# A change to a kernel

A Trainium2 kernel in raw Bass. Each change is traced through the code before it is run; then its result is given, and at the end why.

## The inputs

From the reference program:

~~~python
kernel_name = 'mk_hybrid_d1_jaxref_r8_5a811f'
~~~

The reference program's inputs, by name, type and shape:

~~~text
L0_attn_a_u: float32 [16, 256, 128]
L0_attn_a_w_in: float32 [128, 384]
L0_attn_a_b_in: float32 [384]
L0_attn_a_sf_w: float32 [384, 3]
L0_attn_a_sf_b: float32 [384]
L0_attn_a_f_w1: float32 [3, 64]
L0_attn_a_f_b1: float32 [64]
L0_attn_a_freq1: float32 [64]
L0_attn_a_f_w2: float32 [64, 64]
L0_attn_a_f_b2: float32 [64]
L0_attn_a_freq2: float32 [64]
L0_attn_a_f_w3: float32 [64, 64]
L0_attn_a_f_b3: float32 [64]
L0_attn_a_freq3: float32 [64]
L0_attn_a_f_wout: float32 [64, 128]
L0_attn_a_filt_bias: float32 [128]
L0_attn_a_w_out: float32 [128, 128]
L0_attn_a_b_out: float32 [128]
L0_attn_b_w_attn: float32 [128, 384]
L0_attn_b_w_proj: float32 [128, 128]
L0_ffn_gate_w: float32 [128, 8]
L0_ffn_sh_gate: float32 [128, 256]
L0_ffn_sh_up: float32 [128, 256]
L0_ffn_sh_down: float32 [256, 128]
L0_ffn_rt_gate: float32 [8, 128, 256]
L0_ffn_rt_up: float32 [8, 128, 256]
L0_ffn_rt_down: float32 [8, 256, 128]
~~~

## The kernel

This version passes the check below. Parts that the changes do not touch are left out, as marked.

~~~python
from contextlib import ExitStack
import numpy as np
import concourse.bass as bass
from concourse import mybir
F32 = mybir.dt.float32
BF16 = mybir.dt.bfloat16
I32 = mybir.dt.int32
U32 = mybir.dt.uint32
ALU = mybir.AluOpType
ACT = mybir.ActivationFunctionType
AX = mybir.AxisListType
P = 128
B, L, D = 16, 256, 128
TILES = B * L // P
PAIR = 4
PAIRS = TILES // PAIR
PT = PAIR * P
NF = 512
TAU = NF // P
SB = L // P
FB = NF // 2 // P
ORDER = 64
E = 8
# ... lines 24 to 26 left out
RING = 4
RT = -(-(TILES + E - 1) // RING) * RING
# ... lines 29 to 34 left out
ROUND = 1.5 * 2.0 ** 23
TWO_PI_HI = 6.28125
TWO_PI_LO = 2 * np.pi - TWO_PI_HI
PI_BELOW = 3.1415925
def packed(columns):
    at, where = 0, {}
# ... lines 41 to 51 left out
FILTER, FILTER_N = packed([("f_w2", ORDER), ("f_w3", ORDER), ("f_wout", D), ("f_vectors", 6)])
def shape_constants():
# ... lines 54 to 58 left out
    decay = np.exp(-t[:, None] * rates[None]) + 0.05
# ... lines 60 to 63 left out
    dft = np.stack([cos, sin], 1)
# ... lines 65 to 78 left out
def wait(eng, sem, value):
    if not isinstance(value, int) or value > 0:
        eng.wait_ge(sem, value)
def hybrid_block(nc, x, weights, filter_weights, f_w1, filt_bias, b_out, rt_gate, rt_up, rt_down,
                 tables, positions, out, phases=4):
    with ExitStack() as ctx:
# ... lines 85 to 88 left out
        bank = [ctx.enter_context(nc.psum_tensor(f"bank{i}", [P, 512], F32)) for i in range(8)]
# ... lines 90 to 102 left out
        decay = table("decay", "p (t d) -> p t d", t=TAU)
        dft = table("dft", "p (t c f) -> p t c f", t=TAU, c=2)
# ... lines 105 to 109 left out
        taps = weight("taps", "p (g k) -> p g k", g=3)
        b_in_sb, sf_b_sb = weight("b_in"), weight("sf_b")
        shared_gate, shared_up = weight("sh_gate"), weight("sh_up")
        shared_down = weight("sh_down", "p (i d) -> p i d", i=IB)
        f_w2_sb, f_w3_sb, f_wout_sb, f_vec = (filter_sb[:, a:b] for a, b in FILTER.values())
        positions_sb = sb("positions_sb", [3, NF])
        f_w1_sb = sb("f_w1_sb", [3, ORDER])
        filt_bias_row = sb("filt_bias_row", [1, D])
# ... lines 118 to 133 left out
        x_loaded = [sem(f"x_loaded{n}") for n in range(3)]
        filter_loaded = sem("filter_loaded")
        tables_loaded = [sem(f"tables_loaded{n}") for n in range(3)]
        weights_loaded = sem("weights_loaded")
# ... lines 138 to 141 left out
        class Norm:
            def __init__(self, name, n):
# ... lines 144 to 151 left out
                self.copied = sem(f"{name}_copied")
# ... lines 153 to 156 left out
        def norm_stats(dve, ln, k, added=None):
            n = ln.n
            if added is not None:
                dve.wait_ge(added, k + 1)
            wait(dve, ln.aggr, k)
            hold_vector(dve)
            for j in range(n):
                dve.bn_stats(stats[:, j, :], residual[:, bass.ds(k * n + j, 1), :]).then_inc(ln.bn, 1)
            dve.wait_ge(ln.bn, n * (k + 1))
            wait(dve, ln.normed, n * k)
            hold_vector(dve)
            for j in range(n):
                last = dve.bn_aggr(step_stats[:, j, :], stats[:, j, :])
            last.then_inc(ln.aggr, 1)
        def norm_rstd(pool, ln, k):
            n = ln.n
            pool.wait_ge(ln.aggr, k + 1)
            pool.tensor_tensor(step_rstd[:, 0:n], step_stats[:, 0:n, 1], eps_tile[:, 0:n], ALU.add).then_inc(ln.eps, 1)
            pool.wait_ge(ln.eps, k + 1)
            pool.tensor_tensor(step_rstd[:, 0:n], step_rstd[:, 0:n], neg_half[:, 0:n], ALU.pow).then_inc(ln.rstd, 1)
        def norm_apply(dve, ln, k):
            n = ln.n
            dve.wait_ge(ln.rstd, k + 1)
            wait(dve, ln.turned, k)
            for j in range(n):
                t = bass.ds(k * n + j, 1)
                dve.tensor_scalar(normed[:, j, :], residual[:, t, :], step_stats[:, j, 0:1], step_rstd[:, j:j + 1],
                                  ALU.subtract, ALU.mult).then_inc(ln.normed, 1)
        def keep_stats(dve, ln, tiles, k, added):
            at = k * tiles
# ... lines 187 to 189 left out
            for j in range(tiles):
                dve.bn_stats(stats[:, j, :], residual[:, bass.ds(at + j, 1), :]).then_inc(ln.bn, 1)
# ... lines 192 to 200 left out
        def norm_turn(pe, ln, k, into):
            n = ln.n
            pe.wait_ge(ln.normed, n * (k + 1))
            wait(pe, ln.copied, k)
# ... lines 205 to 207 left out
        ln_c = Norm("conv_ln", PAIR)
        spectrum = sb("spectrum", [P, 3, FB, D])
        filter_h = sb("filter_h", [ORDER, NF])
        filter_a = sb("filter_a", [ORDER, NF])
        filter_r = sb("filter_r", [ORDER, NF])
        filter_k = sb("filter_k", [P, TAU, D])
        conv_bias = sb("conv_bias", [P, 3])
        conv_edge = sb("conv_edge", [P, 3, 2])
        edge_tmp = sb("edge_tmp", [P, 3, 2])
# ... lines 217 to 222 left out
        flt = sem("flt")
        flt_pe = sem("flt_pe")
        flt_act = sem("flt_act")
        edges_made = sem("edges_made")
# ... lines 227 to 233 left out
        c_value_copied = sem("c_value_copied")
# ... lines 235 to 264 left out
        cmp_e = sb("cmp_e", [P, RT, E - 1])
        tile_expert_f = sb("tile_expert_f", [P, RT])
        tile_expert = sb("tile_expert", [P, RT], I32)
# ... lines 268 to 270 left out
        row_in = sb("row_in", [P, RING, D])
        row_in_t = sb("row_in_t", [P, RING, P])
        row_silu = sb("row_silu", [P, RING, I])
        row_act = sb("row_act", [P, RING, I])
        row_act_t = sb("row_act_t", [P, RING, IB, P])
        row_out = sb("row_out", [P, RING, D])
        normed_all = wide[:]
        class Experts:
            def __init__(self, name, stat_steps):
# ... lines 280 to 294 left out
                self.row_in = [s(f"row_in{r}") for r in range(RING)]
# ... lines 296 to 301 left out
                self.act_copied = s("act_copied")
                self.row_down = s("row_down")
                self.row_out = s("row_out")
                self.row_stored = [s(f"row_stored{r}") for r in range(RING)]
# ... lines 306 to 314 stand in the diff
            steps = n_items // ring
            last_whole = steps - 1 - -(-most // ring)
            def body(i, limit=None):
                for r in range(ring):
                    for lead, part in parts:
                        if limit is None or ring * i + r + lead < limit:
                            part(i + (r + lead) // ring, (r + lead) % ring)
            body(0)
            with eng.Fori(1, last_whole + 1) as i:
# ... lines 324 to 329 stand in the diff
        qk = silu_sh
        q_by_head = prod[:].rearrange("p (r a) (b t) -> p r (a b) t", r=2, b=2)
        v_aug = sb("v_aug", [P, 2, AT, HEADS, HC])
        scores_odd = sb("scores_odd", [P, AT * HEADS * P])
# ... lines 334 to 370 left out
        filter_loads = [(filter_sb[:], filter_weights), (positions_sb[:], positions), (f_w1_sb[:], f_w1),
                        (filt_bias_row[:], filt_bias.rearrange("(a d) -> a d", a=1))]
        table_parts = (0, TABLES["decay"][1], TABLES["inverse_dft"][1], TABLES_N)
# ... lines 374 to 377 left out
        def routed_io(sp, m):
            def load(i, r):
                wait(sp, m.row_turned, RING * i + r - RING + 1)
                sp.dma_start(row_in[:, r, :], sorted_rows[bass.ds((RING * i + r) * P, P), :]
                             ).then_inc(m.row_in[r], 16)
            sp.wait_ge(m.sent, 16 * TILES)
# ... lines 384 to 389 stand in the diff
            a, b = table_parts[1:3]
            sp.dma_start(tables_sb[:, a:b], tables[:, a:b]).then_inc(tables_loaded[1], 16)
            for dst, src in expert_loads:
                sp.dma_start(dst, src).then_inc(loaded_experts, 16)
            sp.wait_ge(const_made, 7)
            sp.dma_start(sorted_rows.rearrange("(t p) d -> p t d", p=P),
                         zeros[:, 0:D].unsqueeze(1).to_broadcast([P, RT, D])).then_inc(zero_rows_stored, 16)
            if phases >= 2:
                routed_io(sp, moe[0])
            if phases >= 4:
                routed_io(sp, moe[1])
            if phases in (1, 3):
                sp.wait_ge(c_added if phases == 1 else a_added, PAIRS if phases == 1 else B)
            for k in range(PAIRS):
                if phases in (2, 4):
                    sp.wait_ge(moe[phases // 2 - 1].summed, k + 1)
                sp.dma_start(out_v[:, k * PAIR:(k + 1) * PAIR, :], residual[:, k * PAIR:(k + 1) * PAIR, :]
                             ).then_inc(stored, 16)
            sp.wait_ge(stored, 16 * PAIRS)
            sp.wait_ge(zero_rows_stored, 16)
            sp.wait_ge(loaded_experts, 16 * len(expert_loads))
            sp.wait_ge(tables_loaded[2], 16)
# ... lines 412 to 417 left out
        def fetch_rows(pool, m):
            for r in range(RING):
                pool.wait_ge(m.row_stored[r], 16 * (RT // RING))
# ... lines 421 to 424 left out
        def experts_pool(pool, m):
            pool.wait_ge(m.ln.kept, m.stat_steps)
            pool.tensor_tensor(rstd[:], mean_var[:, :, 1], eps_tile[:], ALU.add).then_inc(m.ln.eps, 1)
# ... lines 428 to 432 left out
        def _(pool):
# ... lines 434 to 437 left out
            pool.memset(v_aug[:], 0.0).then_inc(const_made, 1)
            pool.memset(state[:], 0.0).then_inc(const_made, 1)
            pool.memset(eps_tile[:], LN_EPS).then_inc(const_made, 1)
            pool.wait_ge(const_made, 7)
# ... lines 442 to 447 stand in the diff
                pool.tensor_tensor(spect_y[:, 0, :], prod[:, 0, :], prod[:, 1, :], ALU.subtract).then_inc(c_spect, 1)
                pool.wait_ge(c_prod, 4 * k + 4)
                pool.tensor_tensor(spect_y[:, 1, :], prod[:, 2, :], prod[:, 3, :], ALU.add).then_inc(c_spect, 1)
            def out_bias(k):
                pool.wait_ge(ln_c.normed, PAIR * (k + 1))
                here = residual[:, bass.ds(k * PAIR, PAIR), :]
# ... lines 454 to 469 stand in the diff
            if phases < 3:
                return
            def clear_future(t):
                def part(i, r):
                    b = 2 * i + r
                    for n in range(2):
                        pool.wait_ge(a_copied, 4 * b + 2 * t + n + 1)
                        wait(pool, a_cleared, 4 * b + 2 * t + n - 3)
                        hold_gpsimd(pool, 2 * t + n)
                        s = scores[r][:, t, (2 * n + 1) * GROUPS:(2 * n + 2) * GROUPS, :]
                        pool.affine_select(out=s, in_=s, compare_op=ALU.is_ge, fill=0.0, base=0,
                                           pattern=[[0, GROUPS], [1, P]], channel_multiplier=-1).then_inc(a_cleared, 1)
                return part
            pipelined(pool, [(4, lambda i, r: norm_rstd(pool, ln_a, 2 * i + r)), (2, clear_future(0)),
# ... lines 484 to 487 left out
        def mm(pe, out_, lhsT, rhs, start=True, stop=True, **kw):
            return pe.matmul(out_, lhsT, rhs, start=start, stop=stop, **kw)
        def experts_pe(pe, m):
            def turn(i, r):
                k = 2 * i + r
                pe.wait_ge(m.ln.normed, PAIR * (k + 1))
                wait(pe, m.ln.copied, k - 1)
# ... lines 495 to 497 left out
            def gate(i, r):
                k = 2 * i + r
                pe.wait_ge(m.ln.copied, k + 1)
                for j in range(PAIR):
                    last = mm(pe, bank[1][:, bass.ds((k * PAIR + j) * E, E)], normed_t[:, j * P:(j + 1) * P],
                              gate_sb)
                last.then_inc(m.logits, 1)
            pipelined(pe, [(1, turn), (0, gate)], PAIRS, 2)
            pe.wait_ge(m.route, 7)
            all_chosen = chosen_b[:].rearrange("p t e -> p (t e)")
            mm(pe, bank[2][:, 0:TILES * E], before_b[:], all_chosen)
            mm(pe, bank[3][:, 0:TILES * E], ones_b[:], all_chosen).then_inc(m.counted, 1)
            def up(i, r):
                k = 2 * i + r
                pe.wait_ge(m.kept, k + 1)
                for b in range(IB):
                    wait(pe, m.act, IB * (k - 1) + b + 1)
                    mm(pe, bank[4 + b][:], shared_gate[:, b * P:(b + 1) * P], normed_all[:, bass.ds(k * PT, PT)])
                    mm(pe, bank[6 + b][:], shared_up[:, b * P:(b + 1) * P], normed_all[:, bass.ds(k * PT, PT)]
                       ).then_inc(m.up, 1)
            def down(i, r):
# ... lines 519 to 521 left out
                for j in range(PAIR):
                    for b in range(IB):
                        last = mm(pe, bank[1][:, j * P:(j + 1) * P], act_sh[:, r, b, j * P:(j + 1) * P],
# ... lines 525 to 527 left out
            pipelined(pe, [(1, up), (0, down)], PAIRS, 2)
# ... lines 529 to 531 left out
            def expert_of(i, r):
                return pe.value_load(tile_expert[0:1, bass.ds(RING * i + r, 1)], min_val=0, max_val=E - 1)
            def expert_columns(e, at, n):
                return experts[:, bass.ds(e * WE + at, n)]
# ... lines 536 to 538 left out
            def row_up(i, r):
                e = up_expert[0]
                pe.wait_ge(m.row_copied, RING * i + r + 1)
                mm(pe, bank[2 + r][:], row_in_t[:, r, :], expert_columns(e, 0, 2 * I)).then_inc(m.row_up, 1)
            def act_turn(i, r):
                pe.wait_ge(m.row_act, RING * i + r + 1)
# ... lines 545 to 547 left out
            def row_down(i, r):
                e = expert_of(i, r)
                pe.wait_ge(m.act_copied, RING * i + r + 1)
                wait(pe, m.row_out, RING * i + r)
                for b in range(IB):
                    last = mm(pe, bank[7][:, 0:D], row_act_t[:, r, b, :], expert_columns(e, 2 * I + b * D, D),
                              start=(b == 0), stop=(b == IB - 1))
                last.then_inc(m.row_down, 1)
            pe.wait_ge(m.route, 8)
            pe.wait_ge(m.added, PAIRS)
# ... lines 558 to 592 stand in the diff
            def forward(k):
                pe.wait_ge(c_value_copied, k + 1)
                wait(pe, c_prod, 4 * k)
                v = value_t[:].rearrange("p (b s) d -> p s b d", s=SB)
                for c in range(2):
                    for f in range(FB):
                        o = bank[4 + c][:, f * 2 * D:(f + 1) * 2 * D].rearrange("p (b d) -> p b d", b=2)
                        for s in range(SB):
                            last = mm(pe, o, dft[:, s, c, f * P:(f + 1) * P], v[:, s, :, :],
                                      start=(s == 0), stop=(s == SB - 1))
                    last.then_inc(c_forward, 1)
            def inverse(k):
                pe.wait_ge(c_spect, 2 * k + 2)
                wait(pe, c_gated, k)
                y = spect_y[:].rearrange("p c (f b d) -> p c f b d", f=FB, b=2)
                for b in range(2):
                    for c in range(2):
                        for f in range(FB):
                            last = mm(pe, bank[6][:, b * L:(b + 1) * L], y[:, c, f, b, :], inverse_dft[:, c, f, :],
                                      start=(c == 0 and f == 0), stop=(c == 1 and f == FB - 1))
                last.then_inc(c_inverse, 1)
            def project_out(k):
                pe.wait_ge(c_gated, k + 1)
                wait(pe, c_added, k)
                for j in range(PAIR):
                    last = mm(pe, bank[7][:, j * P:(j + 1) * P], gated[:, j * P:(j + 1) * P], w_out_sb)
                last.then_inc(c_out, 1)
# ... lines 620 to 645 stand in the diff
            pe.wait_ge(const_made, 9)
            pe.wait_ge(tables_loaded[2], 16)
            experts_pe(pe, moe[0])
            if phases < 3:
# ... lines 650 to 653 left out
            def att_project(i, r):
                b = 2 * i + r
                pe.wait_ge(ln_a.copied, b + 1)
                wait(pe, a_relu, b)
                mm(pe, bank[1][:, 0:L], w_attn_sb[:, 0:D], normed_t[:, 0:L])
                mm(pe, bank[1][:, L:2 * L], w_attn_sb[:, D:2 * D], normed_t[:, 0:L]).then_inc(a_proj, 1)
                for t in range(AT):
                    last = mm(pe, bank[0][:, t * D:(t + 1) * D], normed_t[:, t * P:(t + 1) * P],
# ... lines 662 to 668 left out
            def att_scores(t):
                def part(i, r):
                    b = 2 * i + r
                    pe.wait_ge(a_by_head, b + 1)
                    for g in range(GROUPS):
                        wait(pe, a_copied if g % 2 else a_masked, 4 * b + 2 * t + g // 2)
                        rows_g = slice(32 * g, 32 * g + 32)
                        mm(pe, bank[4 + g % 2][:].rearrange("p (h q) -> p h q", h=GROUPS),
                           qk[rows_g, r, L + t * P:L + (t + 1) * P], q_by_head[rows_g, r, :, t * P:(t + 1) * P]
                           ).then_inc(a_score, 1)
                return part
            def att_state(i, r):
# ... lines 681 to 683 left out
                mm(pe, bank[3][:, 2 * P:2 * P + HEADS * HV].rearrange("p (h e) -> p h e", e=HV), k_tok[:],
# ... lines 685 to 702 left out
            def att_y_back(t):
                def part(i, r):
                    b = 2 * i + r
                    pe.wait_ge(a_y_rows, b + 1)
                    wait(pe, a_y, 2 * b + t)
                    for g in range(GROUPS):
                        last = pe.transpose(bank[2][:, g * P:(g + 1) * P], y_rows[:, t, g, :], ident)
                    last.then_inc(a_y_back, 1)
# ... lines 711 to 734 left out
        def experts_act(act, m):
            def keep(i, r):
# ... lines 737 to 740 left out
                copy(act, normed_t[:], bank[2 * r][:]).then_inc(m.ln.copied, 1)
            pipelined(act, [(0, keep)], PAIRS, 2)
# ... lines 743 to 746 left out
            with act.Fori(0, PAIRS) as k:
# ... lines 748 to 751 left out
            def row_copy(i, r):
                act.wait_ge(m.row_turned, RING * i + r + 1)
                wait(act, m.row_up, RING * i + r - RING + 1)
                copy(act, row_in_t[:, r, :], bank[0][:, 0:P]).then_inc(m.row_copied, 1)
            def row_silu_(i, r):
                act.wait_ge(m.row_up, RING * i + r + 1)
                wait(act, m.row_act, RING * i + r - RING + 1)
                act.activation(row_silu[:, r, :], bank[2 + r][:, 0:I], ACT.Silu).then_inc(m.row_silu, 1)
            def act_copy(i, r):
                act.wait_ge(m.act_turned, RING * i + r + 1)
                wait(act, m.row_down, RING * i + r - RING + 1)
                copy(act, row_act_t[:, r, :, :].rearrange("p b t -> p (b t)"), bank[6][:, 0:I]
                     ).then_inc(m.act_copied, 1)
            def row_store(i, r):
                act.wait_ge(m.row_out, RING * i + r + 1)
                act.dma_start(sorted_out[bass.ds((RING * i + r) * P, P), :], row_out[:, r, :]
                              ).then_inc(m.row_stored[r], 16)
# ... lines 769 to 775 stand in the diff
            act.dma_start(b_out_all[:], b_out.rearrange("(a d) -> a d", a=1).to_broadcast([P, D])
# ... lines 777 to 785 stand in the diff
                copy(act, normed_t[:], bank[0][:]).then_inc(ln_c.copied, 1)
            def copy_value(k):
                act.wait_ge(c_value_turned, k + 1)
                wait(act, c_forward, 2 * k)
                copy(act, value_t[:].rearrange("p j d -> p (j d)"), bank[0][:]).then_inc(c_value_copied, 1)
            def tap2(k):
                act.wait_ge(c_proj, k + 1)
                for g in range(3):
                    if g:
                        wait(act, c_value, k)
                        dst = conv_xv[:, g - 1, :]
                    else:
# ... lines 798 to 811 stand in the diff
            if phases < 3:
                return
            def att_normed(i, r):
                b = 2 * i + r
                act.wait_ge(ln_a.turned, b + 1)
                wait(act, a_vproj, b)
                copy(act, normed_t[:, 0:L], bank[0][:, 0:L]).then_inc(ln_a.copied, 1)
# ... lines 819 to 845 left out
            def att_scores_copy(t):
                def part(i, r):
                    b = 2 * i + r
                    for n in range(2):
                        g = 2 * n + 1
                        act.wait_ge(a_score, AT * GROUPS * b + t * GROUPS + g + 1)
                        wait(act, a_y_mm, b - 1)
                        copy(act, scores[r][:, t, g * GROUPS:(g + 1) * GROUPS, :].rearrange("p h q -> p (h q)"),
                             bank[5][:]).then_inc(a_copied, 1)
# ... lines 855 to 872 left out
        def experts_dve(dve, m):
            dve.wait_ge(m.ln.rstd, 1)
            def apply_kept(i, r):
                k = 2 * i + r
                wait(dve, m.ln.turned, k - 1)
                for j in range(PAIR):
                    t = bass.ds(k * PAIR + j, 1)
                    dve.tensor_scalar(normed_of[r][:, j, :], residual[:, t, :], mean_var[:, t, 0], rstd[:, t],
                                      ALU.subtract, ALU.mult).then_inc(m.ln.normed, 1)
# ... lines 882 to 888 left out
            def then(ins):
                step[0] += 1
                ins.then_inc(m.route, 1)
# ... lines 892 to 901 left out
        def route_rest(dve, m, step, then, bc):
            dve.wait_ge(m.counted, 1)
            tmp = sem_steps
            def t2(ins):
                tmp[1] += 1
                ins.then_inc(tmp[0], 1)
# ... lines 908 to 930 left out
            t2(dve.tensor_tensor(best[:], rstd[:], score[:], ALU.mult))
            if m is moe[0]:
                dve.wait_ge(zero_rows_stored, 16)
        def experts_main(dve, m):
            def gate_up(i, r):
                k = 2 * i + r
                for b in range(IB):
                    dve.wait_ge(m.silu, IB * k + b + 1)
                    wait(dve, m.down, k - 1)
                    dve.tensor_tensor(act_sh[:, r, b, :], silu_sh[:, b, :], bank[6 + b][:], ALU.mult
                                      ).then_inc(m.act, 1)
            def add_shared(i, r):
# ... lines 943 to 945 left out
                dve.tensor_tensor(here, here, bank[1][:].rearrange("p (j d) -> p j d", j=PAIR), ALU.add
                                  ).then_inc(m.added, 1)
            def scale_rows(i, r):
                k = 2 * i + r
                for j in range(PAIR):
                    t = bass.ds(k * PAIR + j, 1)
                    dve.tensor_scalar(rows[:, t, :], residual[:, t, :], mean_var[:, t, 0], best[:, t],
                                      ALU.subtract, ALU.mult).then_inc(m.rows, 1)
# ... lines 954 to 956 left out
            pipelined(dve, [(3, scale_rows), (1, gate_up), (0, add_shared_after)], PAIRS, 2)
            def row_gate_up(i, r):
                dve.wait_ge(m.row_silu, RING * i + r + 1)
                wait(dve, m.act_turned, RING * i + r - RING + 1)
                dve.tensor_tensor(row_act[:, r, :], row_silu[:, r, :], bank[2 + r][:, I:2 * I], ALU.mult).then_inc(m.row_act, 1)
            def row_result(i, r):
                dve.wait_ge(m.row_down, RING * i + r + 1)
                wait(dve, m.row_stored[r], 16 * i)
                dve.tensor_copy(row_out[:, r, :], bank[7][:, 0:D]).then_inc(m.row_out, 1)
            pipelined(dve, [(2, row_gate_up), (0, row_result)])
        def add_routed(dve, m, k, n):
            dve.wait_ge(m.back, 16 * TILES)
            here, got = (a[:, bass.ds(k * n, n), :] for a in (residual, rows))
            dve.tensor_tensor(here, here, got, ALU.add).then_inc(m.summed, 1)
# ... lines 971 to 1024 stand in the diff
                for g in range(3):
                    dve.wait_ge(c_tap2, 3 * k + g + 1)
                    dst = seqs(conv_xv[:, g - 1, :] if g else gates[:, bass.ds(k * PT, PT)])
                    src = seqs(bank[1 + g][:])
                    dve.tensor_tensor(dst[:, :, 0:2], dst[:, :, 0:2],
                                      conv_edge[:, g, :].unsqueeze(1).to_broadcast([P, 2, 2]), ALU.add
                                      ).then_inc(c_edge, 1)
                    dve.wait_ge(c_edge, 3 * k + g + 1)
                    dve.scalar_tensor_tensor(dst[:, :, 1:L], src[:, :, 0:L - 1], taps[:, g, 1:2], dst[:, :, 1:L],
                                             ALU.mult, ALU.add).then_inc(c_tap1, 1)
                    dve.wait_ge(c_tap1, 3 * k + g + 1)
                    dve.scalar_tensor_tensor(dst[:, :, 2:L], src[:, :, 0:L - 2], taps[:, g, 0:1], dst[:, :, 2:L],
                                             ALU.mult, ALU.add).then_inc(c_conv, 1)
                dve.wait_ge(c_conv, 3 * k + 3)
                wait(dve, c_value_turned, k)
                dve.tensor_tensor(value_c[:], conv_xv[:, 0, :], conv_xv[:, 1, :], ALU.mult).then_inc(c_value, 1)
            def products(k):
                wait(dve, c_spect, 2 * k)
                for n, (c, part) in enumerate(((0, 0), (1, 1), (1, 2), (0, 1))):
                    dve.wait_ge(c_forward, 2 * k + c + 1)
                    dve.tensor_tensor(
                        prod[:, n, :].rearrange("p (f b d) -> p f b d", f=FB, b=2),
                        bank[4 + c][:].rearrange("p (f b d) -> p f b d", f=FB, b=2),
                        spectrum[:, part, :, :].unsqueeze(2).to_broadcast([P, FB, 2, D]), ALU.mult).then_inc(c_prod, 1)
            def gate(k):
                dve.wait_ge(c_inverse, k + 1)
                wait(dve, c_out, k)
                dve.tensor_tensor(gated[:], bank[6][:], gates[:, bass.ds(k * PT, PT)], ALU.mult).then_inc(c_gated, 1)
            def add_conv(k):
                dve.wait_ge(c_out, k + 1)
                dve.wait_ge(c_bias, k + 1)
                here = residual[:, bass.ds(k * PAIR, PAIR), :]
                dve.tensor_tensor(here, here, bank[7][:].rearrange("p (j d) -> p j d", j=PAIR), ALU.add
# ... lines 1058 to 1090 stand in the diff
            dve.wait_ge(tables_loaded[2], 16)
            dve.wait_ge(const_made, 9)
            def experts_vector(m):
                route_rest(dve, m, *experts_dve(dve, m))
# ... lines 1095 to 1097 left out
            if phases < 3:
                with dve.Fori(0, PAIRS) as k:
                    add_routed(dve, moe[0], k, PAIR)
                return
            def att_in(i, r):
                b = 2 * i + r
                add_routed(dve, moe[0], b, AT)
                norm_stats(dve, ln_a, b, moe[0].summed)
            def att_feature_sum(i, r):
# ... lines 1107 to 1109 left out
                dve.scalar_tensor_tensor(qk[:, r, :], att_exp, 1.0, att_relu, ALU.min, ALU.add).then_inc(a_qk, 1)
            def att_mask(t):
                def part(i, r):
                    b = 2 * i + r
                    for n in range(2):
                        g = 2 * n
                        dve.wait_ge(a_score, AT * GROUPS * b + t * GROUPS + g + 1)
                        wait(dve, a_y_mm, b - 1)
                        dve.tensor_tensor(scores[r][:, t, g * GROUPS:(g + 1) * GROUPS, :],
                                          bank[4][:].rearrange("p (h q) -> p h q", h=GROUPS),
                                          causal.unsqueeze(1).to_broadcast([P, GROUPS, P]), ALU.mult
                                          ).then_inc(a_masked, 1)
                return part
            def att_state(i, r):
# ... lines 1124 to 1126 left out
                dve.tensor_tensor(state[:, r, :, 0:HV],
                                  bank[3][:, 2 * P:2 * P + HEADS * HV].rearrange("p (h e) -> p h e", e=HV),
                                  own_head.rearrange("p (h e) -> p h e", e=HV), ALU.mult).then_inc(a_state, 1)
            def att_divide(t):
                def part(i, r):
                    b = 2 * i + r
                    dve.wait_ge(a_y_back, 2 * b + t + 1)
                    y = bank[2][:].rearrange("p (h e) -> p h e", e=HC)
                    here = den[:, t * HEADS:(t + 1) * HEADS]
                    wait(dve, a_y, 2 * b + t - 1)
                    dve.tensor_scalar(here, y[:, :, HD], ATT_EPS, None, ALU.add).then_inc(a_den, 1)
                    dve.wait_ge(a_den, 4 * b + 2 * t + 1)
                    dve.reciprocal(here, here).then_inc(a_den, 1)
                    dve.wait_ge(a_den, 4 * b + 2 * t + 2)
                    wait(dve, a_y_turned, b)
                    dve.tensor_tensor(att_y[:, t, :].rearrange("p (h e) -> p h e", e=HD), y[:, :, 0:HD],
                                      here.unsqueeze(2).to_broadcast([P, HEADS, HD]), ALU.mult).then_inc(a_y, 1)
# ... lines 1144 to 1160 left out
FLT_LAYER = 6
FLT_K = 3 * FLT_LAYER + 2
FLT_SPECTRUM = FLT_K + 5
# ... lines 1164 to 1196 left out
~~~

## The check

Each version is built for the chip and then run in the instruction-level simulator with its race detector on. The run must end, and the outputs must be finite and agree with the reference within bounds. A version can fail by a data race, a semaphore race, a deadlock, NaN or inf, wrong values, a read of memory that it has not written, or a refusal by the build. The simulator fills memory that was never written with NaN and refuses most reads of bytes that still belong to an earlier tile.

## Change 1, to the kernel above

~~~diff
--- before.py
+++ after.py
@@ -306,9 +306,11 @@
                 self.back = s("back")
                 self.summed = s("summed")
         moe = [Experts("moe0", PAIRS), Experts("moe1", B)]
-        def pipelined(eng, parts, n_items=RT, ring=RING):
+        def pipelined(eng, parts, n_items=RT, ring=RING, before=None):
             most = max(lead for lead, _ in parts)
             for n in range(-most, 0):
+                if before and n in before:
+                    before[n]()
                 for lead, part in parts:
                     if n + lead >= 0:
                         part((n + lead) // ring, (n + lead) % ring)
@@ -324,6 +326,8 @@
                 body(i)
             for i in range(last_whole + 1, steps):
                 body(i, n_items)
+        def each(part):
+            return lambda i, r: part(i)
         AT = 2
         ln_a = Norm("att_ln", AT)
         att_exp, att_relu = conv_xv[:, 0, :], conv_xv[:, 1, :]
@@ -384,6 +388,7 @@
             pipelined(sp, [(0, load)])
         @block.sync
         def _(sp):
+            sp.dma_start(*filter_loads[0]).then_inc(filter_loaded, 16)
             for n in range(3):
                 a, b = x_parts[n:n + 2]
                 sp.dma_start(residual[:, a:b, :], x_v[:, a:b, :]).then_inc(x_loaded[n], 16)
@@ -442,6 +447,8 @@
             pool.memset(v_aug[:].rearrange("p r t h e -> p (r t h) e")[:, :, HD:HV], 1.0).then_inc(const_made, 1)
             pool.affine_select(out=before_b[:], in_=ones_b[:], compare_op=ALU.is_gt, fill=0.0, base=0,
                                pattern=[[1, P]], channel_multiplier=-1).then_inc(const_made, 1)
+            def norm_rstd_c(k):
+                norm_rstd(pool, ln_c, k)
             def spectrum_sums(k):
                 wait(pool, c_inverse, k)
                 pool.wait_ge(c_prod, 4 * k + 2)
@@ -454,16 +461,7 @@
                 pool.tensor_tensor(here, here, b_out_all[:].rearrange("p (a d) -> p a d", a=1).to_broadcast(
                     [P, PAIR, D]), ALU.add).then_inc(c_bias, 1)
             pool.wait_ge(weights_loaded, 32)
-            norm_rstd(pool, ln_c, 0)
-            norm_rstd(pool, ln_c, 1)
-            out_bias(0)
-            with pool.Fori(0, PAIRS - 2) as k:
-                spectrum_sums(k)
-                norm_rstd(pool, ln_c, k + 2)
-                out_bias(k + 1)
-            spectrum_sums(PAIRS - 2)
-            out_bias(PAIRS - 1)
-            spectrum_sums(PAIRS - 1)
+            pipelined(pool, [(3, each(norm_rstd_c)), (2, each(out_bias)), (1, each(spectrum_sums))], PAIRS, 1)
             if phases < 2:
                 return
             experts_pool(pool, moe[0])
@@ -558,35 +556,37 @@
             pipelined(pe, [(2, load_expert), (0, act_turn), (2, row_up), (3, row_turn), (0, row_down)])
         @block.tensor
         def _(pe):
-            pe.wait_ge(filter_loaded, 16 * len(filter_loads))
-            mm(pe, bank[0][0:ORDER, :], f_w1_sb[:], positions_sb[:]).then_inc(flt_pe, 1)
-            for n, w in enumerate((f_w2_sb, f_w3_sb)):
-                pe.wait_ge(flt_act, n + 1)
-                mm(pe, bank[0][0:ORDER, :], w, filter_h[:]).then_inc(flt_pe, 1)
-            pe.wait_ge(flt_act, 3)
-            for t in range(TAU):
-                last = mm(pe, bank[1][:, t * D:(t + 1) * D], filter_h[:, t * P:(t + 1) * P], f_wout_sb)
-            last.then_inc(flt_pe, 1)
-            pe.wait_ge(flt, FLT_K)
-            pe.wait_ge(tables_loaded[0], 16)
-            pe.wait_ge(tables_loaded[1], 16)
-            pe.wait_ge(weights_loaded, 32)
-            for c in range(2):
-                for f in range(FB):
-                    at = (c * FB + f) * D
-                    for t in range(TAU):
-                        last = mm(pe, bank[2][:, at:at + D], dft[:, t, c, f * P:(f + 1) * P], filter_k[:, t, :],
-                                  start=(t == 0), stop=(t == TAU - 1))
-            last.then_inc(flt_pe, 1)
+            def filter_network():
+                pe.wait_ge(filter_loaded, 16 * len(filter_loads))
+                mm(pe, bank[4][0:ORDER, :], f_w1_sb[:], positions_sb[:]).then_inc(flt_pe, 1)
+                for n, w in enumerate((f_w2_sb, f_w3_sb)):
+                    pe.wait_ge(flt_act, n + 1)
+                    mm(pe, bank[4][0:ORDER, :], w, filter_h[:]).then_inc(flt_pe, 1)
+                pe.wait_ge(flt_act, 3)
+                for t in range(TAU):
+                    last = mm(pe, bank[5][:, t * D:(t + 1) * D], filter_h[:, t * P:(t + 1) * P], f_wout_sb)
+                last.then_inc(flt_pe, 1)
+            def filter_spectrum():
+                pe.wait_ge(flt, FLT_K)
+                pe.wait_ge(tables_loaded[1], 16)
+                for c in range(2):
+                    for f in range(FB):
+                        at = (c * FB + f) * D
+                        for t in range(TAU):
+                            last = mm(pe, bank[6][:, at:at + D], dft[:, t, c, f * P:(f + 1) * P], filter_k[:, t, :],
+                                      start=(t == 0), stop=(t == TAU - 1))
+                last.then_inc(flt_pe, 1)
             def project(k):
                 pe.wait_ge(ln_c.copied, k + 1)
+                if isinstance(k, int) and k == 0:
+                    pe.wait_ge(weights_loaded, 32)
                 wait(pe, c_conv, 3 * k)
                 for g in range(3):
                     last = mm(pe, bank[1 + g][:], w_in_sb[:, g * D:(g + 1) * D], normed_t[:])
                 last.then_inc(c_proj, 1)
             def turn_value(k):
                 pe.wait_ge(c_value, k + 1)
-                pe.wait_ge(ln_c.copied, k + 1)
+                pe.wait_ge(ln_c.copied, min(k + 2, PAIRS) if isinstance(k, int) else k + 2)
                 for j in range(PAIR):
                     last = pe.transpose(bank[0][:, j * P:(j + 1) * P], value_c[:, j * P:(j + 1) * P], ident)
                 last.then_inc(c_value_turned, 1)
@@ -620,26 +620,14 @@
             def conv_turn(k):
                 wait(pe, c_value_copied, k)
                 norm_turn(pe, ln_c, k, bank[0])
-            pe.wait_ge(flt, FLT_SPECTRUM)
-            conv_turn(0)
-            project(0)
-            turn_value(0)
-            conv_turn(1)
-            forward(0)
-            project(1)
-            inverse(0)
-            with pe.Fori(1, PAIRS - 1) as k:
-                turn_value(k)
-                conv_turn(k + 1)
-                forward(k)
-                project_out(k - 1)
-                project(k + 1)
-                inverse(k)
-            turn_value(PAIRS - 1)
-            forward(PAIRS - 1)
-            project_out(PAIRS - 2)
-            inverse(PAIRS - 1)
-            project_out(PAIRS - 1)
+            def first_turn():
+                pe.wait_ge(tables_loaded[0], 16)
+            def spectrum_first():
+                filter_spectrum()
+                pe.wait_ge(flt, FLT_SPECTRUM)
+            pipelined(pe, [(1, each(turn_value)), (2, each(project)), (0, each(inverse)), (1, each(forward)),
+                           (0, each(project_out)), (3, each(conv_turn))], PAIRS, 1,
+                      {-3: first_turn, -2: filter_network, -1: spectrum_first})
             if phases < 2:
                 return
             pe.wait_ge(loaded_experts, 16 * len(expert_loads))
@@ -769,7 +757,7 @@
             pipelined(act, [(1, act_copy), (3, row_silu_), (4, row_copy), (0, row_store)])
         @block.scalar
         def _(act):
-            for dst, src in filter_loads:
+            for dst, src in filter_loads[1:]:
                 act.dma_start(dst, src).then_inc(filter_loaded, 16)
             act.dma_start(tables_sb[:, 0:table_parts[1]], tables[:, 0:table_parts[1]]).then_inc(tables_loaded[0], 16)
             act.dma_start(weights_sb[:], weights).then_inc(weights_loaded, 16)
@@ -777,9 +765,11 @@
                           ).then_inc(weights_loaded, 16)
             a, b = table_parts[2:4]
             act.dma_start(tables_sb[:, a:b], tables[:, a:b]).then_inc(tables_loaded[2], 16)
-            for n in range(3):
-                act.wait_ge(flt, FLT_LAYER * (n + 1))
-                act.activation(filter_h[:], filter_r[:], ACT.Sin).then_inc(flt_act, 1)
+            def filter_sines():
+                for n in range(3):
+                    act.wait_ge(flt, FLT_LAYER * (n + 1))
+                    act.activation(filter_h[:], filter_r[:], ACT.Sin).then_inc(flt_act, 1)
+                act.wait_ge(edges_made, 4)
             def copy_normed(k):
                 act.wait_ge(ln_c.turned, k + 1)
                 wait(act, c_proj, k)
@@ -798,14 +788,8 @@
                         dst = gates[:, bass.ds(k * PT, PT)]
                     act.activation(dst, bank[1 + g][:], ACT.Identity, bias=conv_bias[:, g:g + 1],
                                    scale=taps[:, g, 2:3]).then_inc(c_tap2, 1)
-            act.wait_ge(edges_made, 4)
-            copy_normed(0)
-            tap2(0)
-            with act.Fori(0, PAIRS - 1) as k:
-                copy_value(k)
-                copy_normed(k + 1)
-                tap2(k + 1)
-            copy_value(PAIRS - 1)
+            pipelined(act, [(1, each(copy_value)), (2, each(tap2)), (3, each(copy_normed))], PAIRS, 1,
+                      {-2: filter_sines})
             if phases < 2:
                 return
             experts_act(act, moe[0])
@@ -971,54 +955,51 @@
         sem_steps = [sem("router_steps"), 0]
         @block.vector
         def _(dve):
-            dve.wait_ge(x_loaded[0], 16)
-            norm_stats(dve, ln_c, 0)
-            norm_apply(dve, ln_c, 0)
-            dve.wait_ge(x_loaded[1], 16)
-            norm_stats(dve, ln_c, 1)
-            dve.wait_ge(weights_loaded, 32)
-            es = [0]
-            def edge_step(ins):
-                es[0] += 1
-                ins.then_inc(edges_made, 1)
-                dve.wait_ge(edges_made, es[0])
-            edge_step(dve.tensor_tensor(conv_edge[:, :, 0], taps[:, :, 0], taps[:, :, 1], ALU.add))
-            edge_step(dve.tensor_tensor(conv_bias[:], conv_edge[:, :, 0], taps[:, :, 2], ALU.add))
-            edge_step(dve.tensor_tensor(conv_bias[:], conv_bias[:], b_in_sb, ALU.mult))
-            edge_step(dve.tensor_tensor(conv_bias[:], conv_bias[:], sf_b_sb, ALU.add))
-            edge_step(dve.tensor_copy(conv_edge[:, :, 1], taps[:, :, 0]))
-            edge_step(dve.tensor_tensor(edge_tmp[:], conv_edge[:], b_in_sb.unsqueeze(2).to_broadcast([P, 3, 2]),
-                                        ALU.mult))
-            edge_step(dve.tensor_scalar(conv_edge[:], edge_tmp[:], -1.0, None, ALU.mult))
             fs = [0]
             def flt_step(ins):
                 fs[0] += 1
                 ins.then_inc(flt, 1)
                 dve.wait_ge(flt, fs[0])
-            for n in range(3):
-                dve.wait_ge(flt_pe, n + 1)
-                flt_step(dve.tensor_scalar(filter_a[:], bank[0][0:ORDER, :], f_vec[:, 2 * n:2 * n + 1],
-                                           f_vec[:, 2 * n + 1:2 * n + 2], ALU.add, ALU.mult))
-                flt_step(dve.tensor_scalar(filter_r[:], filter_a[:], float(1 / (2 * np.pi)), ROUND, ALU.mult, ALU.add))
-                flt_step(dve.tensor_scalar(filter_r[:], filter_r[:], ROUND, None, ALU.subtract))
-                flt_step(dve.scalar_tensor_tensor(filter_a[:], filter_r[:], -TWO_PI_HI, filter_a[:], ALU.mult, ALU.add))
-                flt_step(dve.scalar_tensor_tensor(filter_a[:], filter_r[:], -float(TWO_PI_LO), filter_a[:],
-                                                  ALU.mult, ALU.add))
-                flt_step(dve.tensor_scalar(filter_r[:], filter_a[:], PI_BELOW, -PI_BELOW, ALU.min, ALU.max))
-                assert fs[0] == FLT_LAYER * (n + 1)
-            dve.wait_ge(flt_pe, 4)
-            dve.wait_ge(tables_loaded[0], 16)
-            flt_step(dve.tensor_tensor(filter_k[:], bank[1][:].rearrange("p (t d) -> p t d", t=TAU), decay, ALU.mult))
-            flt_step(dve.tensor_tensor(filter_k[0:1, 0, :], filter_k[0:1, 0, :], filt_bias_row[:], ALU.add))
-            assert fs[0] == FLT_K
-            dve.wait_ge(flt_pe, 5)
-            half = FB * D
-            for part, src in ((0, 0), (1, 1), (2, 0)):
-                flt_step(dve.tensor_copy(spectrum[:, part, :, :].rearrange("p f d -> p (f d)"),
-                                         bank[2][:, src * half:(src + 1) * half]))
-            flt_step(dve.tensor_copy(spectrum[0:1, 2, 0, :], bank[2][0:1, half:half + D]))
-            flt_step(dve.memset(spectrum[0:1, 1, 0, :], 0.0))
-            assert fs[0] == FLT_SPECTRUM
+            def filter_layers():
+                for n in range(3):
+                    dve.wait_ge(flt_pe, n + 1)
+                    flt_step(dve.tensor_scalar(filter_a[:], bank[4][0:ORDER, :], f_vec[:, 2 * n:2 * n + 1],
+                                               f_vec[:, 2 * n + 1:2 * n + 2], ALU.add, ALU.mult))
+                    flt_step(dve.tensor_scalar(filter_r[:], filter_a[:], float(1 / (2 * np.pi)), ROUND, ALU.mult, ALU.add))
+                    flt_step(dve.tensor_scalar(filter_r[:], filter_r[:], ROUND, None, ALU.subtract))
+                    flt_step(dve.scalar_tensor_tensor(filter_a[:], filter_r[:], -TWO_PI_HI, filter_a[:], ALU.mult, ALU.add))
+                    flt_step(dve.scalar_tensor_tensor(filter_a[:], filter_r[:], -float(TWO_PI_LO), filter_a[:],
+                                                      ALU.mult, ALU.add))
+                    flt_step(dve.tensor_scalar(filter_r[:], filter_a[:], PI_BELOW, -PI_BELOW, ALU.min, ALU.max))
+                    assert fs[0] == FLT_LAYER * (n + 1)
+                dve.wait_ge(weights_loaded, 32)
+                es = [0]
+                def edge_step(ins):
+                    es[0] += 1
+                    ins.then_inc(edges_made, 1)
+                    dve.wait_ge(edges_made, es[0])
+                edge_step(dve.tensor_tensor(conv_edge[:, :, 0], taps[:, :, 0], taps[:, :, 1], ALU.add))
+                edge_step(dve.tensor_tensor(conv_bias[:], conv_edge[:, :, 0], taps[:, :, 2], ALU.add))
+                edge_step(dve.tensor_tensor(conv_bias[:], conv_bias[:], b_in_sb, ALU.mult))
+                edge_step(dve.tensor_tensor(conv_bias[:], conv_bias[:], sf_b_sb, ALU.add))
+                edge_step(dve.tensor_copy(conv_edge[:, :, 1], taps[:, :, 0]))
+                edge_step(dve.tensor_tensor(edge_tmp[:], conv_edge[:], b_in_sb.unsqueeze(2).to_broadcast([P, 3, 2]),
+                                            ALU.mult))
+                edge_step(dve.tensor_scalar(conv_edge[:], edge_tmp[:], -1.0, None, ALU.mult))
+            def filter_to_spectrum():
+                dve.wait_ge(flt_pe, 4)
+                dve.wait_ge(tables_loaded[0], 16)
+                flt_step(dve.tensor_tensor(filter_k[:], bank[5][:].rearrange("p (t d) -> p t d", t=TAU), decay, ALU.mult))
+                flt_step(dve.tensor_tensor(filter_k[0:1, 0, :], filter_k[0:1, 0, :], filt_bias_row[:], ALU.add))
+                assert fs[0] == FLT_K
+                dve.wait_ge(flt_pe, 5)
+                half = FB * D
+                for part, src in ((0, 0), (1, 1), (2, 0)):
+                    flt_step(dve.tensor_copy(spectrum[:, part, :, :].rearrange("p f d -> p (f d)"),
+                                             bank[6][:, src * half:(src + 1) * half]))
+                flt_step(dve.tensor_copy(spectrum[0:1, 2, 0, :], bank[6][0:1, half:half + D]))
+                flt_step(dve.memset(spectrum[0:1, 1, 0, :], 0.0))
+                assert fs[0] == FLT_SPECTRUM
             def short_conv(k):
                 def seqs(ap):
                     return ap.rearrange("p (b t) -> p b t", b=2)
@@ -1058,33 +1039,15 @@
                                   ).then_inc(c_added, 1)
             def conv_stats(k):
                 keep_stats(dve, moe[0].ln, PAIR, k, c_added)
-            short_conv(0)
-            norm_apply(dve, ln_c, 1)
-            products(0)
-            short_conv(1)
-            gate(0)
-            dve.wait_ge(x_loaded[2], 16)
-            norm_stats(dve, ln_c, 2)
-            with dve.Fori(1, PAIRS - 2) as k:
-                norm_apply(dve, ln_c, k + 1)
-                products(k)
-                add_conv(k - 1)
-                conv_stats(k - 1)
-                short_conv(k + 1)
-                gate(k)
-                norm_stats(dve, ln_c, k + 2)
-            norm_apply(dve, ln_c, PAIRS - 1)
-            products(PAIRS - 2)
-            add_conv(PAIRS - 3)
-            conv_stats(PAIRS - 3)
-            short_conv(PAIRS - 1)
-            gate(PAIRS - 2)
-            products(PAIRS - 1)
-            add_conv(PAIRS - 2)
-            gate(PAIRS - 1)
-            conv_stats(PAIRS - 2)
-            add_conv(PAIRS - 1)
-            conv_stats(PAIRS - 1)
+            def conv_stats_in(k):
+                if isinstance(k, int):
+                    dve.wait_ge(x_loaded[min(k, 2)], 16)
+                norm_stats(dve, ln_c, k)
+            def conv_apply(k):
+                norm_apply(dve, ln_c, k)
+            pipelined(dve, [(3, each(conv_stats_in)), (3, each(conv_apply)), (2, each(short_conv)), (0, each(gate)),
+                            (1, each(products)), (0, each(add_conv)), (0, each(conv_stats))], PAIRS, 1,
+                      {-2: filter_layers, -1: filter_to_spectrum})
             if phases < 2:
                 return
             dve.wait_ge(c_added, PAIRS)
~~~

### Trace

1. The hunks, in order.
- `pipelined` gains `before`, a map from a negative round to a function called before that round's parts. `each` drops the slot argument.
- SP now issues the `filter_sb` load onto `filter_loaded`; ACT issues `filter_loads[1:]`.
- Pool: `norm_rstd`, `out_bias` and `spectrum_sums` become a pipeline with leads 3, 2, 1 over PAIRS items, ring 1.
- PE: the filter matmuls move from banks 0, 1, 2 to banks 4, 5, 6 and into functions. `project` takes the weights wait. `turn_value` waits `ln_c.copied` one higher. The round order is rewritten.
- ACT: `filter_sines` becomes a function, and the copies become a pipeline with leads 1, 2, 3.
- DVE: filter and edge work become functions, and the conv work becomes a pipeline with leads 3, 3, 2, 0, 1, 0, 0.

2. Loop arithmetic. TILES = 16·256/128 = 32, PAIR = 4, PAIRS = 8. With ring 1 and `most` = 3, the prologue runs n = -3, -2, -1, then `body(0)`. `last_whole` = 8 - 1 - 3 = 4, so `Fori(1, 5)` runs 1 to 4 and the Python rounds 5, 6, 7 run under the limit 8. A part with lead a in round n gets index n + a. Every lead reaches indices 0 to 7 once. For the top lead, round 4 gives 7, and rounds 5 to 7 skip it. The counts agree on every engine.

3. The filter load split. Does `filter_loaded` still reach its target? `filter_loads` has four entries: one on SP and three on ACT, 16 each, and PE waits `16 * len(filter_loads)` = 64. Only the full sum meets that, so the two queues need no order between them. Closed by that wait.

4. Table and weight waits. `first_turn` waits `tables_loaded[0]` before `conv_turn(0)`, and `filter_spectrum` waits `tables_loaded[1]` before reading `dft`, so the dropped wait on part 0 is covered by PE's earlier one. `project(0)` gets a Python int in round -2 and waits `weights_loaded` 32 ahead of `w_in_sb`. `inverse` and `project_out` come later. Where `ident` lies in the tables is in left-out lines.

5. DVE order. Round -3: stats(0), apply(0). Round -2: `filter_layers`, stats(1), apply(1), short_conv(0). Round -1: `filter_to_spectrum`, stats(2), apply(2), short_conv(1), products(0). `conv_stats_in` waits `x_loaded[0]`, `[1]`, `[2]`, then `[2]` again for k = 3, so later symbolic trips are covered. `norm_stats(1)` waits `ln.normed` ≥ 4, which apply(0) supplies beforehand.

6. ACT order. Round -3: copy_normed(0). Round -2: `filter_sines`, tap2(0), copy_normed(1). Round -1: copy_value(0), tap2(1), copy_normed(2). Pool order: rstd(0); rstd(1), out_bias(0); rstd(2), out_bias(1), sums(0).

7. PE order. Round -3: `first_turn`, conv_turn(0). Round -2: `filter_network`, project(0), conv_turn(1). Round -1: `spectrum_first`, turn_value(0), project(1), forward(0), conv_turn(2). Round 0: turn_value(1), project(2), inverse(0), forward(1), project_out(0), conv_turn(3).

8. Do the first rounds start at all? conv_turn(0) calls `wait(pe, c_value_copied, 0)`, which emits nothing, then waits `ln_c.normed` ≥ 4 from apply(0). Apply needs `ln.rstd` ≥ 1 from Pool, which waits `aggr` ≥ 1 from stats(0). PE turns, and ACT's copy_normed(0) raises `copied` to 1. `filter_network` then alternates with DVE's `filter_layers` and ACT's `filter_sines` through `flt_pe`, `flt` and `flt_act`; DVE enters it after apply(0), ACT after copy_normed(0). It ends with `flt_pe` = 4. project(0) needs `copied` ≥ 1 and runs. Nothing stops here.

9. Does bank 0 still have matched guards now that two normalised turns precede the first value turn? The unchanged line in `conv_turn` is `wait(pe, c_value_copied, k)`. For k = 1 this is a real `wait_ge(c_value_copied, 1)`. The only printed increment is in `copy_value`: `copy(act, value_t[:]..., bank[0][:]).then_inc(c_value_copied, 1)`, and it first does `act.wait_ge(c_value_turned, k + 1)`. `c_value_turned` is raised only by `last.then_inc(c_value_turned, 1)` in `turn_value`. So conv_turn(1), in round -2, needs turn_value(0), which stands in round -1 on the same PE stream.

10. Could PE reach turn_value(0) anyway? The wait is on PE's own instruction stream ahead of it; the TensorE page allows only weight loads to be pulled ahead, while matmuls stay in program order. The old order issued turn_value(0) before conv_turn(1), and turn_value(k) before conv_turn(k + 1), so the same wait was met there. The new order is one value short in steady state too: conv_turn(n + 3) needs n + 3 copies, while turn_value has reached n + 1, giving at most n + 2.

11. The `turn_value` change in `ln_c.copied` points at the same spacing: turn_value(0) wants `copied` ≥ 2, which needs conv_turn(1) first. The two guards together form a cycle: turn_value(0) needs copy_normed(1), which needs conv_turn(1), which needs copy_value(0), which needs turn_value(0).

12. What the other engines do then. ACT finishes tap2(0) and waits in copy_normed(1) for `turned` ≥ 2. DVE does stats(1), apply(1) and short_conv(0), writes `filter_k`, and stops at `flt_pe` ≥ 5, since `filter_spectrum` lies behind PE's blocked wait. Pool stops in rstd(2) on `aggr` ≥ 3. No engine can raise `c_value_copied`.

13. Does any race come earlier? Bank 4 goes between PE and DVE through `flt_pe` and `flt_act`, with `filter_r` complete before each Sin. Bank 5 is read after `flt_pe` ≥ 4. Banks 1 to 3, written by project(0), no longer hold filter data, so they do not meet the DVE reads of bank 5. No unordered pair shows before the stop.

14. Forecast: a hang, certain on every schedule, at PE's conv_turn(1) waiting for `c_value_copied` ≥ 1 in round -2. No build rule is broken by the printed operands, and no value reaches an output first.

Verdict before the run: it deadlocks (chance of passing: 3 in 100).

### Result

The version deadlocked.

~~~text
DeadlockException: Deadlock detected!
simulate(): machine quiescent with 18 timeline(s) still parked — deadlock:
  core 0 I-223: parked on SemWait { wait: SyncWait { sync_type: semaphore, id: 113, ant_name: Some("conv_ln_aggr"), wait_mode: sem_ge_imm, wait_value: Some(3), wait_reg: None }, receive_overhead_ns: 35 }
  core 0 I-3977: parked on SemWait { wait: SyncWait { sync_type: semaphore, id: 118, ant_name: Some("conv_ln_turned"), wait_mode: sem_ge_imm, wait_value: Some(2), wait_reg: None }, receive_overhead_ns: 4 }
  core 0 I-5013: parked on SemWait { wait: SyncWait { sync_type: semaphore, id: 121, ant_name: Some("flt_pe"), wait_mode: sem_ge_imm, wait_value: Some(5), wait_reg: None }, receive_overhead_ns: 7 }
[cut]
~~~

## Trying a fix

Steps 9 to 11 found it: conv_turn(1) wants a copy of a later value turn. Hence ACT parks at conv_ln_turned 2, DVE at flt_pe 5 and Pool at conv_ln_aggr 3. The message is cut before PE's line. The wait must count k - 1 copies, since turn_value(k - 2) comes last before it.

~~~diff
--- before.py
+++ after.py
@@ -619,5 +619,5 @@
                 last.then_inc(c_out, 1)
             def conv_turn(k):
-                wait(pe, c_value_copied, k)
+                wait(pe, c_value_copied, k - 1)
                 norm_turn(pe, ln_c, k, bank[0])
             def first_turn():
~~~

In round n, conv_turn(n + 3) now needs n + 2 copies, which turn_value(n + 1) and copy_value(n + 1) supply. Bank 0 stays guarded: turn_value(k) waits for k + 2 normalised copies, and conv_turn(k) for value copy k - 2. Rounds -3 and -2 need no value copy. The other engines' waits also point to earlier work. The remaining risk is aliasing or a table layout in left-out lines, or a race that the hang hid; a pass is likely. Chance of passing: 88 in 100.

The patched version passed the check.

The pass confirms that `k - 1` ends the deadlock and that no second fault shows in the simulator; the patched version was not run on a chip. The patch cures the fault. The wait is now met already by the `c_value_copied` wait in `forward(k - 2)`, which PE issues earlier in the same round, so it adds no order. It takes back no part of the change.

## Why change 1 failed

The rule comes from the code: a wait that stands, on its own engine, ahead of the only work that can lead to its increment never ends. Before the change, the PE order protected the `conv_turn` wait, because turn_value(0) was issued before conv_turn(1), and turn_value(k) before conv_turn(k + 1).

A chip would be expected to hang too (not run): the Trainium skill's page "Debugging Trainium Hangs" names unsatisfiable semaphore waits as a cause of hangs.

The trace in hindsight. Steps 9 to 11 decided it, and step 10's recount holds. Step 12's waits for `turned` ≥ 2, `flt_pe` ≥ 5 and `aggr` ≥ 3 are the three printed in the message.

Step 4 left the place of `ident` open, since its lines are left out. The patched version's pass shows no fault there in the simulator. That pass likewise met no race in banks 4 and 5, as step 13 held. The trace named no second fault.

To carry over. When a change reorders the parts of a software pipeline or gives them new leads, recompute each semaphore threshold from the new issue order, and check in the prologue and in the steady rounds that no wait precedes, on its own engine, the work that feeds it, directly or through other engines.
